# A change to a kernel

A Trainium2 kernel in raw Bass. Each change is traced through the code before it is run; then its result is given, and at the end why.

## The inputs

The reference program's inputs, by name, type and shape:

~~~text
L0_attn_x: float32 [4, 512, 128]
L0_attn_gamma: float32 [128]
L0_attn_beta: float32 [128]
L0_attn_Wg: float32 [128, 128]
L0_attn_bg: float32 [128]
L0_attn_Wc: float32 [128, 128]
L0_attn_bc: float32 [128]
L0_ffn_Wfc_s: float32 [128, 512]
L0_ffn_bfc_s: float32 [512]
L0_ffn_Wproj_s: float32 [512, 128]
L0_ffn_bproj_s: float32 [128]
L0_ffn_Wr: float32 [128, 8]
L0_ffn_Wfc: float32 [8, 128, 512]
L0_ffn_bfc: float32 [8, 512]
L0_ffn_Wproj: float32 [8, 512, 128]
L0_ffn_bproj: float32 [8, 128]
~~~

## The kernel

This version passes the check below. Parts that the changes do not touch are left out, as marked.

~~~python
from contextlib import ExitStack, contextmanager
import concourse.bass as bass
from concourse import mybir
F32 = mybir.dt.float32
F16 = mybir.dt.float16
I32 = mybir.dt.int32
ALU = mybir.AluOpType
ACT = mybir.ActivationFunctionType
AX = mybir.AxisListType
ds = bass.ds
P = 128
NB, T_SEQ, C = 4, 512, 128
N = NB * T_SEQ
NT = N // P
TG = T_SEQ // P
E = 8
HID = 512
J = HID // P
U = 4
G = -(-((2 * N + E * (P - 1)) // P) // U) * U
K = 2
KN = K * N
NC = K * NT
BODIES = G // U
AHEAD = 24
EPS = 1e-5
X_SCALE = 1024.0
TOP = 2.0 ** 14
TINY = 2.0 ** -40
BIG = 1e30
LAYERS = 2
assert G % U == 0 and C == P
def macaron(nc, x_in, gamma, beta, wg, bg, wc, bc, wfc_s, bfc_s, wproj_s, bproj_s, wr, wfc, bfc, wproj, bproj, out):
    x_rows = x_in.rearrange("b (t p) c -> p (b t) c", p=P)
    out_rows = out.rearrange("b (t p) c -> p (b t) c", p=P)
    xsplit_dram = [nc.dram_tensor(f"xsplit_{i}", (N, 2 * C), F16, kind="Internal").ap() for i in range(LAYERS)]
    routed_dram = [nc.dram_tensor(f"routed_{i}", (KN + G * P, C), F32, kind="Internal").ap() for i in range(LAYERS)]
    with ExitStack() as ctx:
        def sb(name, shape, dt=F32):
            return ctx.enter_context(nc.sbuf_tensor(name, shape, dt))
        def sem(name):
            return ctx.enter_context(nc.semaphore(name))
        ps = ctx.enter_context(nc.psum_tensor("ps", [P, 8 * 512], F32))
        def bank(b, n=512):
            return ps[:, b * 512:b * 512 + n]
        xs = sb("xs", [P, N])
        xn = sb("xn", [P, N])
        xsplit = sb("xsplit", [P, NT, 2, C], F16)
        xT = sb("xT", [P, 2, N], F16)
        xT32 = xT[:, :, :].bitcast(F32)
        wraw = sb("wraw", [P, 2 * (E + 1) * HID])
        w1raw = wraw[:, 0:(E + 1) * HID].rearrange("p (e h) -> p e h", e=E + 1)
        w2raw = wraw[:, (E + 1) * HID:].rearrange("p (e j c) -> p e j c", e=E + 1, j=J)
        w1 = sb("w1", [P, E + 1, 2, HID], F16)
        w2 = sb("w2", [P, E + 1, J, 2, C], F16)
        w1f = w1[:, :, :, :].rearrange("p e s h -> p (e s h)")
        w2f = w2[:, :, :, :, :].rearrange("p e j s c -> p (e j s c)")
        wr_raw = sb("wr_raw", [P, E])
        wr16 = sb("wr16", [P, 2, E], F16)
        b1rows = sb("b1rows", [(E + 1) * J, P])
        b1_all = sb("b1_all", [P, E * HID])
        b1T = sb("b1T", [P, (E + 1) * J])
        b2rows = sb("b2rows", [E + 1, C])
        w_att_raw = sb("w_att_raw", [P, 2, C])
        w_att = sb("w_att", [P, 2, C])
        cols = sb("cols", [P, 4])
        half_bg = sb("half_bg", [P, 1])
        ident = sb("ident", [P, P])
        ident16 = sb("ident16", [P, P], F16)
        before = sb("before", [P, P], F16)
        ones16 = sb("ones16", [P, P], F16)
        ones_row = sb("ones_row", [4, P])
        rank8 = sb("rank8", [P, E])
        lane = sb("lane", [P, P], F16)
        slot_tile = sb("slot_tile", [P, G], F16)
        pair_no = sb("pair_no", [P, NC], F16)
        own_lane = sb("own_lane", [P, 1])
        carry = sb("carry", [P, E * NT])
        spare_row = sb("spare_row", [P, G])
        minus_half = sb("minus_half", [P, K, TG])
        bn = sb("bn", [P, NT, 6])
        moments = sb("moments", [P, NT, 2])
        veps = sb("veps", [P, NT])
        rstd = sb("rstd", [P, NT])
        att_v = sb("att_v", [P, 3, NT])
        att_q = sb("att_q", [P, 2, NT])
        att_r = sb("att_r", [P, 2, NT])
        peak = sb("peak", [P, 6])
        peak_max = sb("peak_max", [4, 1])
        peak_diag = sb("peak_diag", [4, 4])
        peak_all = sb("peak_all", [P, 6])
        bound = sb("bound", [P, 8])
        pow2 = sb("pow2", [P, 8])
        inv = sb("inv", [P, 8])
        scale_w = sb("scale_w", [P, 8])
        un = sb("un", [P, 8])
        logits = sb("logits", [P, NT, E])
        logits2 = sb("logits2", [P, NT, E])
        pick = sb("pick", [P, 3, NT * E])
        best = sb("best", [P, K, NT])
        top_rank = sb("top_rank", [P, NT])
        chosen = sb("chosen", [P, K, NT, E])
        gap = sb("gap", [P, NT])
        gap_tanh = sb("gap_tanh", [P, NT])
        gate = sb("gate", [P, K, NT])
        gate_un = sb("gate_un", [P, K, NT])
        gates = sb("gates", [P, NT, E + 1])
        gates_k = sb("gates_k", [P, K, NT, E])
        gatesT = sb("gatesT", [E + 1, N])
        used = sb("used", [P, E * NT], F16)
        upto = sb("upto", [P, E * NT])
        ahead = sb("ahead", [P, E * NT], F16)
        total = sb("total", [P, E], F16)
        tiles_i = sb("tiles_i", [P, 2, E], I32)
        tiles = sb("tiles", [P, E])
        tile_end = sb("tile_end", [P, E])
        tile_start = sb("tile_start", [P, E])
        ones8 = sb("ones8", [P, E])
        slot_of = sb("slot_of", [P, E * NT])
        slot_k = sb("slot_k", [P, K, NT * E])
        slot = sb("slot", [P, NC])
        slot_i = sb("slot_i", [P, 3, NC], I32)
        slot_g = sb("slot_g", [P, NC], F16)
        slot_p = sb("slot_p", [P, NC], F16)
        in_tile = sb("in_tile", [P, NC, G], F16)
        in_tile_id = sb("in_tile_id", [P, NC, 2, G], F16)
        held = sb("held", [P, 2, G])
        row_id = sb("row_id", [P, G])
        rt = sb("rt", [P, 5, G])
        ended = sb("ended", [P, G, E])
        gather_row = sb("gather_row", [P, G], I32)
        scatter_row = sb("scatter_row", [P, G], I32)
        tile_expert = sb("tile_expert", [P, G], I32)
        h_sh = sb("h_sh", [P, J, T_SEQ])
        hs_sh = sb("hs_sh", [P, 2, J, T_SEQ], F16)
        xg = sb("xg", [P, G * 2 * C], F16)
        in_lane = xg[:, 0:NC * P].rearrange("p (n l) -> p n l", n=NC)
        xatt = xg[:, 0:2 * N].bitcast(F32)
        routed = wraw[:, 0:K * N]
        xgT = sb("xgT", [P, 2, 2 * P], F16)
        h = h_sh[:, 0:2]
        hs = hs_sh[:, :, :, :].rearrange("p s j t -> p j s t")[:, 0:2]
        up_sum = h_sh[:, 2:4]
        y_low = sb("y_low", [P, 2, C])
        y = sb("y", [P, U, C])
        att = wraw[:, K * N:K * N + 5 * 2 * T_SEQ].rearrange("p (k b t) -> p k b t", k=5, b=2)
        normT, zt, at_, bt, ht = (att[:, k] for k in range(5))
        zh = h_sh[:, 0:2]
        x_loaded = [sem(f"x_loaded_{g}") for g in range(NB)]
        small_loaded = sem("small_loaded")
        shared_loaded = sem("shared_loaded")
        routed_loaded = sem("routed_loaded")
        consts_made = sem("consts_made")
        pool_step = sem("pool_step")
        dve_step = sem("dve_step")
        var_ready = sem("var_ready")
        rstd_ready = sem("rstd_ready")
        ln_ready = sem("ln_ready")
        ln_high = sem("ln_high")
        att_var_ready = sem("att_var_ready")
        att_rstd_ready = sem("att_rstd_ready")
        xatt_ready = sem("xatt_ready")
        peaks_ready = sem("peaks_ready")
        peaksT_ready = sem("peaksT_ready")
        peak_diag_ready = sem("peak_diag_ready")
        peaks_spread = sem("peaks_spread")
        att_w_turned = sem("att_w_turned")
        scales_ready = sem("scales_ready")
        weights_hi = sem("weights_hi")
        router_w_ready = sem("router_w_ready")
        weights_split = sem("weights_split")
        weights_low = sem("weights_low")
        xsplit_ready = sem("xsplit_ready")
        xsplit_stored = sem("xsplit_stored")
        xT_turned = sem("xT_turned")
        xT_ready = sem("xT_ready")
        logits_ready = sem("logits_ready")
        used_ready = sem("used_ready")
        rank_ready = sem("rank_ready")
        gap_ready = sem("gap_ready")
        gap_tanh_ready = sem("gap_tanh_ready")
        in_tile_ready = sem("in_tile_ready")
        pair_ids_ready = sem("pair_ids_ready")
        lane_ids_ready = sem("lane_ids_ready")
        in_lane_ready = sem("in_lane_ready")
        held_ready = sem("held_ready")
        rows_ready = sem("rows_ready")
        experts_ready = sem("experts_ready")
        gates_ready = sem("gates_ready")
        gates_turned = sem("gates_turned")
        gatesT_ready = sem("gatesT_ready")
        bias_ready = sem("bias_ready")
        bias_moved = sem("bias_moved")
        bias_added = sem("bias_added")
        sh_up = sem("sh_up")
        sh_gelu = sem("sh_gelu")
        sh_high = sem("sh_high")
        sh_split = sem("sh_split")
        sh_down = sem("sh_down")
        gathered = [sem(f"gathered_{k}") for k in range(U)]
        scattered = [sem(f"scattered_{k}") for k in range(U)]
        xg_turned = sem("xg_turned")
        xgT_ready = sem("xgT_ready")
        b1_loaded = sem("b1_loaded")
        sum_ready = sem("sum_ready")
# ... lines 206 to 226 left out
        SMALL = 10
        block = ctx.enter_context(nc.Block())
        class Steps:
            def __init__(self, eng, own_sem):
                self.eng, self.own_sem, self.count, self.moving = eng, own_sem, 0, 0
            def link(self, ins):
                ins.then_inc(self.own_sem, 1)
                self.count += 1
                self.eng.wait_ge(self.own_sem, self.moving + self.count)
            @contextmanager
            def loop(self, trips, links):
                start = self.count
                with self.eng.Fori(0, trips) as i:
                    self.moving = i * links
                    yield i
                self.moving = 0
                assert self.count == start + links, (self.count - start, links)
                self.count = start + trips * links
        @block.sync
        def _(sp):
# ... lines 247 to 258 left out
            for layer in range(LAYERS):
# ... lines 260 to 263 left out
                for k in range(U):
                    sp.wait_ge(scattered[k], 16 * BODIES * (layer + 1))
                for g in range(NB):
                    for k in range(K):
# ... lines 268 to 278 left out
        def _(pool):
# ... lines 280 to 302 left out
            def ln_rstd(layer, g):
                at = slice(g * TG, (g + 1) * TG)
                pool.wait_ge(var_ready, layer * NB + g + 1)
                steps.link(pool.tensor_scalar(veps[:, at], moments[:, at, 1], EPS, X_SCALE ** -2.0, ALU.add, ALU.mult))
                pool.tensor_tensor(rstd[:, at], veps[:, at], minus_half[:, 0], ALU.pow).then_inc(rstd_ready, 1)
            def att_rstd(g):
                at = slice(g * TG, (g + 1) * TG)
                pool.wait_ge(att_var_ready, g + 1)
                pool.tensor_tensor(att_r[:, :, at], att_q[:, :, at], minus_half[:, :, :], ALU.pow
                                   ).then_inc(att_rstd_ready, 1)
            for g in range(NB):
                ln_rstd(0, g)
            for layer in range(LAYERS):
# ... lines 316 to 319 left out
                def add_bias(g):
                    at = slice(g * T_SEQ, (g + 1) * T_SEQ)
                    pool.wait_ge(bias_moved, layer * NB + g + 1)
                    pool.tensor_tensor(xs[:, at], xs[:, at], xn[:, at], ALU.add).then_inc(bias_added, 1)
# ... lines 324 to 327 left out
                def gather(i):
                    k, n = i % U, i // U
                    if layer * BODIES + n:
                        pool.wait_ge(gathered[k], 16 * (layer * BODIES + n))
                    pool.indirect_dma_start(
                        out=xg[:, i * 2 * C:(i + 1) * 2 * C], out_offset=None, in_=xsplit_dram[layer][:, :],
                        in_offset=bass.IndirectOffsetOnAxis(ap=gather_row[:, i:i + 1], axis=0),
                    ).then_inc(gathered[k], 16)
# ... lines 336 to 359 left out
        def _(act):
# ... lines 361 to 370 left out
            def ln_hi(layer, g):
                act.wait_ge(ln_ready, layer * NB + g + 1)
                act.copy(xsplit[:, g * TG:(g + 1) * TG, 0, :],
                         xn[:, g * T_SEQ:(g + 1) * T_SEQ].rearrange("p (t c) -> p t c", c=C)).then_inc(ln_high, 1)
            def move_xT(layer, g):
                act.wait_ge(xT_turned, layer * NB + g + 1)
                act.copy(xT32[:, :, g * (T_SEQ // 2):(g + 1) * (T_SEQ // 2)],
                         bank(4 + g % 2).rearrange("p (s t) -> p s t", s=2)).then_inc(xT_ready, 1)
            for g in range(NB):
                ln_hi(0, g)
                if g:
                    move_xT(0, g - 1)
            move_xT(0, NB - 1)
            for layer in range(LAYERS):
                def sh_act(g, j):
                    act.wait_ge(sh_up, layer * NB * J + g * J + j + 1)
                    act.activation(h_sh[:, j, :], bank(j), ACT.Gelu_apprx_tanh, scale=un[:, 0:1],
                                   bias=b1T[:, E * J + j:E * J + j + 1]).then_inc(sh_gelu, 1)
                def sh_hi(g, j):
                    if j < J - layer:
                        act.wait_ge(sh_gelu, layer * NB * J + g * J + j + 1)
                        act.activation(hs_sh[:, 0, j, :], h_sh[:, j, :], ACT.Identity,
                                       scale=scale_w[:, 2:3]).then_inc(sh_high, 1)
                def high_weights(which, q):
                    e = slice(q * E // NB, (q + 1) * E // NB)
                    act.wait_ge(scales_ready, 1)
                    if which == 0:
                        act.activation(w1[:, e, 0, :], w1raw[:, e], ACT.Identity,
                                       scale=scale_w[:, 4:5]).then_inc(weights_hi, 1)
                    else:
                        act.activation(w2[:, e, :, 0, :], w2raw[:, e], ACT.Identity,
                                       scale=scale_w[:, 5:6]).then_inc(weights_hi, 1)
                for j in range(3):
                    sh_act(0, j)
                    if j:
                        sh_hi(0, j - 1)
                act.wait_ge(gap_ready, layer + 1)
                act.activation(gap_tanh[:, :], gap[:, :], ACT.Tanh, scale=un[:, 5:6]).then_inc(gap_tanh_ready, 1)
                sh_act(0, 3)
                sh_hi(0, 2)
                sh_hi(0, 3)
                def move_gates(g):
                    act.wait_ge(gates_turned, layer * NB + g + 1)
                    act.copy(gatesT[:, g * T_SEQ:(g + 1) * T_SEQ], bank((7, 5, 5, 4)[g])[0:E + 1, :]
                             ).then_inc(gatesT_ready, 1)
                def move_bias(g):
                    act.wait_ge(bias_ready, layer * NB + g + 1)
                    act.copy(xn[:, g * T_SEQ:(g + 1) * T_SEQ], bank((4, 7, 7, 5)[g])).then_inc(bias_moved, 1)
                for g in (0, 2):
                    move_gates(g)
                    move_gates(g + 1)
                    move_bias(g)
                    move_bias(g + 1)
                for g in range(1, NB):
                    sh_act(g, 0)
                    for j in range(J):
                        if j + 1 < J:
                            sh_act(g, j + 1)
                        sh_hi(g, j)
                    if layer == 0 and g <= 2:
                        for q in range(NB):
                            high_weights(g - 1, q)
                def gelu(i, par):
                    act.wait_ge(sum_ready, layer * G + i + 1)
                    act.activation(h[:, par, :], up_sum[:, par, :], ACT.Gelu_apprx_tanh).then_inc(gelu_ready, 1)
                def high(i, par):
                    act.wait_ge(h_slots_turned, layer * G + i + 1)
                    act.activation(hs[:, par, 0, :], bank(2 + par), ACT.Identity,
                                   scale=scale_w[:, 6:7]).then_inc(high_ready, 1)
                def move_low(i, par):
                    act.wait_ge(down_ready, layer * G + i + 1)
                    act.copy(y_low[:, par, :], bank(4 + par)[:, C:2 * C]).then_inc(y_low_ready, 1)
                gelu(0, 0)
                gelu(1, 1)
                high(0, 0)
                with act.Fori(0, BODIES - 1) as n:
                    for k in range(U):
                        gelu(n * U + k + 2, k % 2)
                        high(n * U + k + 1, (k + 1) % 2)
                        move_low(n * U + k, k % 2)
                for i in range(G - U, G):
                    if i + 2 < G:
                        gelu(i + 2, i % 2)
                    if i + 1 < G:
                        high(i + 1, (i + 1) % 2)
                    move_low(i, i % 2)
                if layer == 0:
                    for s in range(1, NB + 4):
                        b, par = s - 1, (s - 1) % 2
                        if s <= NB:
                            act.wait_ge(xatt_ready, b + 1)
                            act.wait_ge(att_rstd_ready, b + 1)
                            for t in range(b * TG, (b + 1) * TG):
                                ins = act.activation(xn[:, t * C:(t + 1) * C], xatt[:, t * C:(t + 1) * C],
                                                     ACT.Identity, scale=att_r[:, 1, t:t + 1])
                            ins.then_inc(norm_ready, 1)
                        if s >= 4:
                            move_xT(1, s - 4)
                        if s <= NB:
                            act.wait_ge(norm_turned, b + 1)
                            act.activation(normT[:, par], bank(0), ACT.Identity, scale=cols[:, 0:1],
                                           bias=cols[:, 1:2]).then_inc(normT_ready, 1)
                            act.wait_ge(gates_in, b + 1)
                            if b >= 2:
                                act.wait_ge(hT_ready, b - 1)
                            act.activation(zh[:, par], bank(1), ACT.Tanh, scale=0.5,
                                           bias=half_bg[:, 0:1]).then_inc(tanh_ready, 1)
                            act.wait_ge(tanh_ready, b + 1)
                            act.activation(zt[:, par], zh[:, par], ACT.Copy, scale=0.5, bias=0.5)
                            act.activation(at_[:, par], zh[:, par], ACT.Copy, scale=-0.5,
                                           bias=0.5).then_inc(z_ready, 1)
                        if 3 <= s < NB + 3:
                            ln_hi(1, s - 3)
        @block.vector
        def _(dve):
            steps = Steps(dve, dve_step)
            regs = [dve.alloc_register(f"dve_expert_{k}") for k in range(U)]
            link = steps.link
            def add_stats(g):
                for t in range(g * TG, (g + 1) * TG):
                    ins = dve.bn_stats(bn[:, t, :], xs[:, t * C:(t + 1) * C])
                link(ins)
                for t in range(g * TG, (g + 1) * TG):
                    ins = dve.bn_aggr(moments[:, t, :], bn[:, t, :])
                return ins
            def normalize(dst, factor, g):
                for t in range(g * TG, (g + 1) * TG):
                    ins = dve.tensor_scalar(dst[:, t * C:(t + 1) * C], xs[:, t * C:(t + 1) * C], moments[:, t, 0:1],
                                            factor[:, t:t + 1], ALU.subtract, ALU.mult)
                return ins
            def ln_norm(layer, g):
                dve.wait_ge(rstd_ready, layer * NB + g + 1)
                normalize(xn, rstd, g).then_inc(ln_ready, 1)
            def ln_low(layer, g):
                dve.wait_ge(ln_high, layer * NB + g + 1)
                dve.tensor_tensor(xsplit[:, g * TG:(g + 1) * TG, 1, :],
                                  xn[:, g * T_SEQ:(g + 1) * T_SEQ].rearrange("p (t c) -> p t c", c=C),
                                  xsplit[:, g * TG:(g + 1) * TG, 0, :], ALU.subtract).then_inc(xsplit_ready, 1)
            def spread_peaks(n, first, rnd):
                dve.wait_ge(peaksT_ready, rnd)
                link(dve.tensor_reduce(peak_max[0:n, :], bank(7)[0:n, 0:P], AX.X, ALU.max))
                dve.tensor_scalar(peak_diag[0:n, 0:n], ident[0:n, 0:n], peak_max[0:n, 0:1], None,
                                  ALU.mult).then_inc(peak_diag_ready, 1)
                dve.wait_ge(peaks_spread, rnd)
                dve.tensor_copy(peak_all[:, first:first + n], bank(7, n))
                link(dve.tensor_copy(bound[:, first:first + n], bank(7, n)))
            def scales(c, n, u):
                at = slice(c, c + n)
                link(dve.scalar_tensor_tensor(bound[:, c + 2:c + 3], bound[:, c:c + 1], float(P), peak_all[:, 2:3],
                                              ALU.mult, ALU.add))
                link(dve.tensor_scalar(pow2[:, at].bitcast(I32), bound[:, at].bitcast(I32), 0x7F800000, None,
                                       ALU.bitwise_and))
                link(dve.tensor_scalar(pow2[:, at], pow2[:, at], TINY, None, ALU.max))
                dve.tensor_scalar(un[:, u:u + 1], pow2[:, c:c + 1], 1.0 / (TOP * X_SCALE), None, ALU.mult)
                dve.scalar_tensor_tensor(un[:, u + 1:u + 2], pow2[:, c + 2:c + 3], TOP ** -2.0, pow2[:, c + 1:c + 2],
                                         ALU.mult, ALU.mult)
                link(dve.reciprocal(inv[:, at], pow2[:, at]))
                link(dve.tensor_scalar(scale_w[:, at], inv[:, at], TOP, None, ALU.mult))
# ... lines 529 to 548 left out
            def split_shared():
                for raw, hi, lo, col in ((w1raw[:, E], w1[:, E, 0], w1[:, E, 1], 0),
                                         (w2raw[:, E], w2[:, E, :, 0], w2[:, E, :, 1], 1)):
                    link(dve.tensor_scalar(hi, raw, scale_w[:, col:col + 1], None, ALU.mult))
                    ins = dve.scalar_tensor_tensor(lo, raw, scale_w[:, col:col + 1], hi, ALU.mult, ALU.subtract)
                ins.then_inc(weights_split, 1)
            def routed_scales():
                spread_peaks(2, 4, 2)
                scales(4, 3, 2)
                dve.memset(pick[:, 2, 0:1], 0.0).then_inc(scales_ready, 1)
            def choose(k, src):
                v = [pick[:, n, :].rearrange("p (t e) -> p t e", e=E) for n in range(2)]
                ranks = rank8[:, :].unsqueeze(1).broadcast_to([P, NT, E])
                link(dve.tensor_reduce(best[:, k, :], src, AX.X, ALU.max))
                link(dve.tensor_tensor(v[0], src, best[:, k, :].unsqueeze(2).broadcast_to([P, NT, E]), ALU.is_equal))
                link(dve.tensor_tensor(v[1], v[0], ranks, ALU.mult))
                link(dve.tensor_reduce(top_rank[:, :], v[1], AX.X, ALU.max))
                link(dve.tensor_tensor(chosen[:, k], ranks, top_rank[:, :].unsqueeze(2).broadcast_to([P, NT, E]),
                                       ALU.is_equal))
            def sh_lo(layer, g, j):
                if layer and j == J - 1:
                    dve.wait_ge(sh_gelu, layer * NB * J + g * J + j + 1)
                    link(dve.tensor_scalar(hs_sh[:, 0, j, :], h_sh[:, j, :], scale_w[:, 2:3], None, ALU.mult))
                else:
                    dve.wait_ge(sh_high, layer * NB * J + g * (J - layer) + j + 1)
                dve.scalar_tensor_tensor(hs_sh[:, 1, j, :], h_sh[:, j, :], scale_w[:, 2:3], hs_sh[:, 0, j, :],
                                         ALU.mult, ALU.subtract).then_inc(sh_split, 1)
            def sh_add(layer, g):
                at = slice(g * T_SEQ, (g + 1) * T_SEQ)
                dve.wait_ge(bias_added, layer * NB + g + 1)
                dve.wait_ge(sh_down, layer * NB + g + 1)
                dve.scalar_tensor_tensor(xs[:, at], bank(4 + g % 2), un[:, 4:5], xs[:, at], ALU.mult, ALU.add)
            def low_weights(which, q):
                e = slice(q * E // NB, (q + 1) * E // NB)
                dve.wait_ge(weights_hi, which * NB + q + 1)
                if which == 0:
                    return dve.scalar_tensor_tensor(w1[:, e, 1, :], w1raw[:, e], scale_w[:, 4:5], w1[:, e, 0, :],
                                                    ALU.mult, ALU.subtract)
                return dve.scalar_tensor_tensor(w2[:, e, :, 1, :], w2raw[:, e], scale_w[:, 5:6], w2[:, e, :, 0, :],
                                                ALU.mult, ALU.subtract)
# ... lines 589 to 618 left out
                sh_lo(layer, 0, 0)
                dve.wait_ge(rank_ready, layer + 1)
                link(dve.tensor_scalar(tiles_i[:, 0, :], bank(6)[:, P:P + E], float(P - 1), None, ALU.add))
                link(dve.tensor_scalar(tiles_i[:, 1, :], tiles_i[:, 0, :], 7, None, ALU.logical_shift_right))
                link(dve.tensor_copy(tiles[:, :], tiles_i[:, 1, :]))
                link(dve.tensor_tensor_scan(tile_end[:, :], ones8[:, :], tiles[:, :], 0.0, ALU.mult, ALU.add))
                link(dve.tensor_tensor(tile_start[:, :], tile_end[:, :], tiles[:, :], ALU.subtract))
                link(dve.scalar_tensor_tensor(slot_of[:, :].rearrange("p (e t) -> p e t", e=E),
                                              tile_start[:, :].unsqueeze(2).broadcast_to([P, E, NT]), float(P),
                                              bank(6, P).rearrange("p (e t) -> p e t", e=E), ALU.mult, ALU.add))
                sk = [slot_k[:, k, :].rearrange("p (t e) -> p t e", e=E) for k in range(K)]
                for k in range(K):
                    ins = dve.tensor_tensor(sk[k], chosen[:, k], slot_of[:, :].rearrange("p (e t) -> p t e", e=E),
                                            ALU.mult)
                link(ins)
                for k in range(K):
                    ins = dve.tensor_reduce(slot[:, k * NT:(k + 1) * NT], sk[k], AX.X, ALU.add)
                link(ins)
                link(dve.tensor_copy(slot_i[:, 0, :], slot[:, :]))
                dve.tensor_scalar(slot_i[:, 1, :], slot_i[:, 0, :], 7, None, ALU.logical_shift_right)
                link(dve.tensor_scalar(slot_i[:, 2, :], slot_i[:, 0, :], P - 1, None, ALU.bitwise_and))
                dve.tensor_copy(slot_g[:, :], slot_i[:, 1, :])
                link(dve.tensor_copy(slot_p[:, :], slot_i[:, 2, :]))
                dve.tensor_tensor(in_tile[:, :, :], slot_tile[:, :].unsqueeze(1).broadcast_to([P, NC, G]),
                                  slot_g[:, :].unsqueeze(2).broadcast_to([P, NC, G]), ALU.is_equal
                                  ).then_inc(in_tile_ready, 1)
                sh_lo(layer, 0, 1)
                dve.wait_ge(in_tile_ready, layer + 1)
                dve.tensor_scalar(in_tile_id[:, :, 1, :], in_tile[:, :, :], own_lane[:, 0:1], None, ALU.mult
                                  ).then_inc(lane_ids_ready, 1)
                for half in range(2):
                    at = slice(half * NC // 2, (half + 1) * NC // 2)
                    dve.tensor_tensor(in_lane[:, at, :], lane[:, :].unsqueeze(1).broadcast_to([P, NC // 2, P]),
                                      slot_p[:, at].unsqueeze(2).broadcast_to([P, NC // 2, P]), ALU.is_equal
                                      ).then_inc(in_lane_ready, 1)
                    sh_lo(layer, 0, 2 + half)
                dve.wait_ge(held_ready, layer + 1)
                link(dve.tensor_copy(held[:, :, :].rearrange("p s g -> p (s g)"), bank(6, 2 * G)))
                link(dve.scalar_tensor_tensor(row_id[:, :], held[:, 0, :], float(P), held[:, 1, :], ALU.mult, ALU.add))
                link(dve.tensor_scalar(rt[:, 0, :], row_id[:, :], -float(P), None, ALU.add))
                dve.tensor_scalar(rt[:, 1, :], rt[:, 0, :], float(N), -float(N), ALU.is_ge, ALU.mult)
                link(dve.scalar_tensor_tensor(rt[:, 2, :], rt[:, 0, :], 0.0, spare_row[:, :], ALU.is_lt, ALU.mult))
                dve.tensor_tensor(scatter_row[:, :], rt[:, 0, :], rt[:, 2, :], ALU.add)
                link(dve.tensor_tensor(rt[:, 3, :], rt[:, 0, :], rt[:, 1, :], ALU.add))
                dve.tensor_scalar(gather_row[:, :], rt[:, 3, :], 0.0, None, ALU.max).then_inc(rows_ready, 1)
                link(dve.tensor_tensor(ended[:, :, :], slot_tile[:, :].unsqueeze(2).broadcast_to([P, G, E]),
                                       tile_end[:, :].unsqueeze(1).broadcast_to([P, G, E]), ALU.is_ge))
                link(dve.tensor_reduce(rt[:, 4, :], ended[:, :, :], AX.X, ALU.add))
                dve.tensor_scalar(tile_expert[:, :], rt[:, 4, :], float(E - 1), None, ALU.min
                                  ).then_inc(experts_ready, 1)
            def make_gates(layer):
                dve.wait_ge(gap_tanh_ready, layer + 1)
                dve.tensor_scalar(gate[:, 0, :], gap_tanh[:, :], -0.25, 0.25, ALU.mult, ALU.add)
                link(dve.tensor_scalar(gate[:, 1, :], gap_tanh[:, :], 0.25, 0.25, ALU.mult, ALU.add))
                for k in range(K):
                    ins = dve.tensor_tensor(gates_k[:, k], chosen[:, k],
                                            gate[:, k, :].unsqueeze(2).broadcast_to([P, NT, E]), ALU.mult)
                link(ins)
                dve.tensor_tensor(gates[:, :, 0:E], gates_k[:, 0], gates_k[:, 1], ALU.add).then_inc(gates_ready, 1)
            def routed_tiles(layer):
                def move_xg(i, par):
                    dve.wait_ge(xg_turned, layer * G + i + 1)
                    dve.tensor_copy(xgT[:, par, :], bank(6 + par, P).bitcast(F16)).then_inc(xgT_ready, 1)
                def add_b1(i, par, e):
                    dve.wait_ge(up_ready, layer * G + i + 1)
                    dve.scalar_tensor_tensor(up_sum[:, par, :], bank(par), un[:, 2:3], b1_all[:, ds(e * HID, HID)],
                                             ALU.mult, ALU.add).then_inc(sum_ready, 1)
                def expert_regs(first, n):
                    dve.load(regs[0:n], tile_expert[0:1, ds(first, n)])
                    return [dve.snap(r, min_val=0, max_val=E - 1) for r in regs[0:n]]
                def low(i, par):
                    dve.wait_ge(high_ready, layer * G + i + 1)
                    dve.scalar_tensor_tensor(hs[:, par, 1, :], bank(2 + par), scale_w[:, 6:7], hs[:, par, 0, :],
                                             ALU.mult, ALU.subtract).then_inc(split_ready, 1)
                def sum_y(i, k, sent):
                    if sent is not None:
                        dve.wait_ge(scattered[k], 16 * sent)
                    dve.wait_ge(y_low_ready, layer * G + i + 1)
                    dve.tensor_tensor(y[:, k, :], bank(4 + k % 2, C), y_low[:, k % 2, :], ALU.add).then_inc(y_ready, 1)
                def body(n, sent):
                    last = isinstance(n, int) and n == BODIES - 1
                    e = expert_regs(n * U + 2, U - 2 if last else U)
                    for k in range(U):
                        i = n * U + k
                        if not last or k + 2 < U:
                            add_b1(i + 2, k % 2, e[k])
                        if not last or k + 1 < U:
                            low(i + 1, (k + 1) % 2)
                        sum_y(i, k, sent)
                        if not last:
                            move_xg(i + 4, k % 2)
                if layer == 0:
                    dve.wait_ge(b1_loaded, 16)
                e = expert_regs(0, 2)
                move_xg(0, 0)
                move_xg(1, 1)
                add_b1(0, 0, e[0])
                move_xg(2, 0)
                add_b1(1, 1, e[1])
                low(0, 0)
                move_xg(3, 1)
                body(0, layer * BODIES if layer else None)
                with dve.Fori(1, BODIES - 1) as n:
                    body(n, layer * BODIES + n)
                body(BODIES - 1, layer * BODIES + BODIES - 1)
            def combine(layer, g):
                dve.wait_ge(routed_back[g], 16 * K * (layer + 1))
                for k in range(K):
                    for t in range(g * TG, (g + 1) * TG):
                        at = slice(t * C, (t + 1) * C)
                        ins = dve.scalar_tensor_tensor(xs[:, at], routed[:, k * N + t * C:k * N + (t + 1) * C],
                                                       gate_un[:, k, t:t + 1], xs[:, at], ALU.mult, ALU.add)
                    if k == 0:
                        link(ins)
                return ins
            def att_stats(g):
                at = slice(g * TG, (g + 1) * TG)
                link(add_stats(g))
                dve.tensor_scalar(att_q[:, 0, at], moments[:, at, 1], EPS, None, ALU.add)
                link(dve.tensor_scalar(att_v[:, 0, at], moments[:, at, 1], EPS, None, ALU.add))
                link(dve.reciprocal(att_v[:, 1, at], att_v[:, 0, at]))
                link(dve.tensor_tensor(att_v[:, 2, at], moments[:, at, 1], att_v[:, 1, at], ALU.mult))
                dve.tensor_scalar(att_q[:, 1, at], att_v[:, 2, at], EPS, None, ALU.add).then_inc(att_var_ready, 1)
            def gru():
                for s in range(NB + 4):
                    if 1 <= s <= NB:
                        dve.wait_ge(att_rstd_ready, s)
                        normalize(xatt, att_r[:, 0], s - 1).then_inc(xatt_ready, 1)
                    if 2 <= s < NB + 2:
                        b, par = s - 2, s % 2
                        dve.wait_ge(cand_in, b + 1)
                        dve.wait_ge(z_ready, b + 1)
                        if b >= 2:
                            dve.wait_ge(h_turned, b - 1)
                        link(dve.scalar_tensor_tensor(bt[:, par], bank(2), cols[:, 3:4], zt[:, par],
                                                      ALU.add, ALU.mult))
                        dve.tensor_tensor_scan(ht[:, par], at_[:, par], bt[:, par], 0.0, ALU.mult,
                                               ALU.add).then_inc(hT_ready, 1)
                    if s < NB:
                        link(combine(0, s))
                        att_stats(s)
                    if 3 <= s < NB + 3:
                        ln_norm(1, s - 3)
                    if 2 <= s < NB + 2:
                        b = s - 2
                        dve.wait_ge(h_turned, b + 1)
                        dve.wait_ge(x_sum_ready, b + 1)
                        link(dve.tensor_tensor(xs[:, b * T_SEQ:(b + 1) * T_SEQ], bank(3),
                                               xs[:, b * T_SEQ:(b + 1) * T_SEQ], ALU.add))
                        add_stats(b).then_inc(var_ready, 1)
                    if 3 <= s < NB + 3:
                        ln_low(1, s - 3)
            def routed_peaks():
                dve.wait_ge(routed_loaded, 32)
                dve.tensor_reduce(peak[:, 4:5], w1raw[:, 0:E].rearrange("p e h -> p (e h)"), AX.X, ALU.max,
                                  apply_absolute_value=True)
                dve.tensor_reduce(peak[:, 5:6], w2raw[:, 0:E].rearrange("p e j c -> p (e j c)"), AX.X, ALU.max,
                                  apply_absolute_value=True).then_inc(peaks_ready, 1)
            dve.wait_ge(consts_made, 1)
            for g in range(NB):
                dve.wait_ge(x_loaded[g], 16)
# ... lines 780 to 800 left out
        def _(pe):
            def transpose_peaks(n, first, rnd):
                pe.wait_ge(peaks_ready, rnd)
                pe.transpose(bank(7)[0:n, 0:P], peak[:, first:first + n], ident[:, :]).then_inc(peaksT_ready, 1)
                pe.wait_ge(peak_diag_ready, rnd)
                pe.matmul(bank(7, n), ones_row[0:n, :], peak_diag[0:n, 0:n], start=True,
                          stop=True).then_inc(peaks_spread, 1)
            def three(out, wh, wl, xh, xl, first, last):
                pe.matmul(out, wh, xh, start=first, stop=False, skip_group_check=True)
                pe.matmul(out, wh, xl, start=False, stop=False, skip_group_check=True)
                return pe.matmul(out, wl, xh, start=False, stop=last, skip_group_check=True)
            regs = [pe.alloc_register(f"expert_{k}") for k in range(U + 3)]
            pe.wait_ge(consts_made, 1)
            def prepare_weights():
                transpose_peaks(4, 0, 1)
                pe.wait_ge(small_loaded, 16 * (SMALL + 1))
                pe.transpose(bank(0, (E + 1) * J), b1rows[:, :], ident[0:(E + 1) * J, 0:(E + 1) * J])
                pe.transpose(bank(1)[:, 0:C], w_att_raw[:, 0], ident[:, :])
                pe.transpose(bank(1)[:, C:2 * C], w_att_raw[:, 1], ident[:, :]).then_inc(att_w_turned, 1)
            def turn_x(layer, g):
                pe.wait_ge(xsplit_ready, layer * NB + g + 1)
                if g >= 2:
                    pe.wait_ge(xT_ready, layer * NB + g - 1)
                for s in range(2):
                    for t in range(TG):
                        ins = pe.transpose(bank(4 + g % 2).bitcast(F16)[:, s * T_SEQ + t * P:s * T_SEQ + (t + 1) * P],
                                           xsplit[:, g * TG + t, s, :], ident16[:, :])
                ins.then_inc(xT_turned, 1)
            def router(layer, g):
                pe.wait_ge(xT_ready, layer * NB + g + 1)
                for t in range(g * TG, (g + 1) * TG):
                    at = slice(t * 2 * E, (t + 1) * 2 * E)
                    pe.matmul(bank(7)[:, at], xT[:, 0, t * P:(t + 1) * P], wr16[:, :, :].rearrange("p s e -> p (s e)"),
                              start=True, stop=False)
                    ins = pe.matmul(bank(7)[:, at], xT[:, 1, t * P:(t + 1) * P],
                                    wr16[:, :, :].rearrange("p s e -> p (s e)"), start=False, stop=True)
                ins.then_inc(logits_ready, 1)
# ... lines 838 to 843 left out
            for layer in range(LAYERS):
                def sh_first(g, j):
                    three(bank(j), w1[:, E, 0, j * P:(j + 1) * P], w1[:, E, 1, j * P:(j + 1) * P],
                          xT[:, 0, g * T_SEQ:(g + 1) * T_SEQ], xT[:, 1, g * T_SEQ:(g + 1) * T_SEQ], True, True
                          ).then_inc(sh_up, 1)
                def sh_second(g, j):
                    pe.wait_ge(sh_split, layer * NB * J + g * J + j + 1)
                    for t in range(TG):
                        hh, hl = (hs_sh[:, s, j, t * P:(t + 1) * P] for s in range(2))
                        ins = three(bank(4 + g % 2)[:, t * C:(t + 1) * C], hh, hl, w2[:, E, j, 0], w2[:, E, j, 1],
                                    j == 0 and t == 0, j == J - 1)
                    if j == J - 1:
                        ins.then_inc(sh_down, 1)
                def turn_gates(g, b):
                    for t in range(TG):
                        ins = pe.transpose(bank(b)[0:E + 1, t * P:(t + 1) * P], gates[:, g * TG + t, :], ident[:, :])
                    ins.then_inc(gates_turned, 1)
                def gate_biases(g, b):
                    pe.wait_ge(gatesT_ready, layer * NB + g + 1)
                    for t in range(TG):
                        ins = pe.matmul(bank(b)[:, t * P:(t + 1) * P],
                                        gatesT[:, (g * TG + t) * P:(g * TG + t + 1) * P], b2rows[:, :], start=True,
                                        stop=True)
                    ins.then_inc(bias_ready, 1)
                def held_pairs():
                    pe.wait_ge(pair_ids_ready, layer + 1)
                    pe.wait_ge(lane_ids_ready, layer + 1)
                    for n in range(NC):
                        if n % (NC // 2) == 0:
                            pe.wait_ge(in_lane_ready, layer * 2 + n // (NC // 2) + 1)
                        ins = pe.matmul(bank(6, 2 * G), in_lane[:, n, :], in_tile_id[:, n].rearrange("p s g -> p (s g)"),
                                        start=(n == 0), stop=(n == NC - 1))
                    ins.then_inc(held_ready, 1)
# ... lines 877 to 895 left out
                for g in range(NB):
                    if g == 1:
                        pe.wait_ge(bias_moved, layer * NB + NB)
                    if layer == 0 and g == 1:
                        transpose_peaks(2, 4, 2)
                    for j in range(J):
                        if g == 0 and j == 1:
                            held_pairs()
                        sh_second(g, j)
                        if g + 1 < NB:
                            sh_first(g + 1, j)
                def turn(i, k, sent):
                    pe.wait_ge(gathered[k % U], 16 * (layer * BODIES + sent))
                    for s in range(2):
                        ins = pe.transpose(bank(6 + k % 2, P).bitcast(F16)[:, s * P:(s + 1) * P],
                                           xg[:, ds(i * 2 * C + s * C, C)], ident16[:, :])
                    ins.then_inc(xg_turned, 1)
                def up(i, par, e):
                    pe.wait_ge(xgT_ready, layer * G + i + 1)
                    wh, wl = (w1f[:, ds(e * (2 * HID) + s * HID, HID)] for s in range(2))
                    xh, xl = xgT[:, par, 0:P], xgT[:, par, P:2 * P]
                    pe.matmul(bank(par), xh, wh, start=True, stop=False)
                    pe.matmul(bank(par), xl, wh, start=False, stop=False)
                    pe.matmul(bank(par), xh, wl, start=False, stop=True).then_inc(up_ready, 1)
                def turn_h(i, par):
                    pe.wait_ge(gelu_ready, layer * G + i + 1)
                    for j in range(J):
                        ins = pe.transpose(bank(2 + par)[:, j * P:(j + 1) * P], h[:, par, j * P:(j + 1) * P],
                                           ident[:, :])
                    ins.then_inc(h_slots_turned, 1)
                def down(i, par, e):
                    pe.wait_ge(split_ready, layer * G + i + 1)
                    for j in range(J):
                        hh, hl = (hs[:, par, s, j * P:(j + 1) * P] for s in range(2))
                        at = e * (2 * HID) + j * 2 * C
                        pe.matmul(bank(4 + par, 2 * C), hh, w2f[:, ds(at, 2 * C)], start=(j == 0), stop=False,
                                  skip_group_check=True)
                        ins = pe.matmul(bank(4 + par, C), hl, w2f[:, ds(at, C)], start=False, stop=(j == J - 1),
                                        skip_group_check=True)
                    ins.then_inc(down_ready, 1)
                def expert_regs(first, n, regs):
                    pe.load(regs[0:n], tile_expert[0:1, ds(first, n)])
                    return [pe.snap(r, min_val=0, max_val=E - 1) for r in regs[0:n]]
                pe.wait_ge(experts_ready, layer + 1)
                if layer == 0:
                    pe.wait_ge(weights_low, 1)
                e = expert_regs(0, 3, regs)
                turn(0, 0, 1)
                turn(1, 1, 1)
                up(0, 0, e[0])
                turn(2, 2, 1)
                up(1, 1, e[1])
                turn_h(0, 0)
                turn(3, 3, 1)
                up(2, 0, e[2])
                with pe.Fori(0, BODIES - 1) as n:
                    e = expert_regs(n * U, U + 3, regs)
                    for k in range(U):
                        turn_h(n * U + k + 1, (k + 1) % 2)
                        down(n * U + k, k % 2, e[k])
                        turn(n * U + k + 4, k, n + 2)
                        up(n * U + k + 3, (k + 1) % 2, e[k + 3])
                e = expert_regs(G - U, U, regs)
                for k in range(U):
                    i = G - U + k
                    if i + 1 < G:
                        turn_h(i + 1, (k + 1) % 2)
                    down(i, k % 2, e[k])
                    if i + 3 < G:
                        up(i + 3, (k + 1) % 2, e[k + 3])
                if layer == 0:
                    for s in range(1, NB + 4):
                        b, par = s - 1, (s - 1) % 2
                        if s >= 4:
                            turn_x(1, s - 4)
                        if s <= NB:
                            pe.wait_ge(norm_ready, b + 1)
                            for t in range(TG):
                                ins = pe.transpose(bank(0)[:, t * P:(t + 1) * P],
                                                   xn[:, b * T_SEQ + t * C:b * T_SEQ + (t + 1) * C], ident[:, :])
                            ins.then_inc(norm_turned, 1)
                        if s >= 4:
                            router(1, s - 4)
                        if s <= NB:
                            pe.wait_ge(normT_ready, b + 1)
                            if b:
                                pe.wait_ge(hT_ready, b)
                            pe.matmul(bank(1), w_att[:, 0], normT[:, par], start=True, stop=True).then_inc(gates_in, 1)
                            pe.matmul(bank(2), w_att[:, 1], normT[:, par], start=True, stop=True).then_inc(cand_in, 1)
                        if 2 <= s < NB + 2:
                            b, par = s - 2, s % 2
                            pe.wait_ge(hT_ready, b + 1)
                            if b:
                                pe.wait_ge(var_ready, NB + b)
                            for t in range(TG):
                                ins = pe.transpose(bank(3)[:, t * P:(t + 1) * P], ht[:, par, t * P:(t + 1) * P],
                                                   ident[:, :])
                            ins.then_inc(h_turned, 1)
_INS = ["L0_attn_x", "L0_attn_gamma", "L0_attn_beta", "L0_attn_Wg", "L0_attn_bg", "L0_attn_Wc", "L0_attn_bc",
        "L0_ffn_Wfc_s", "L0_ffn_bfc_s", "L0_ffn_Wproj_s", "L0_ffn_bproj_s", "L0_ffn_Wr", "L0_ffn_Wfc", "L0_ffn_bfc",
        "L0_ffn_Wproj", "L0_ffn_bproj"]
def kernel(**inputs):
    import numpy as np
    import concourse.bacc as bacc
    from concourse.bass_utils import run_bass_kernel_spmd
    nc = bacc.Bacc("TRN2", target_bir_lowering=False, num_devices=1)
    arrays, args = {}, []
    for name in _INS:
        a = np.ascontiguousarray(inputs[name])
        arrays[f"in_{name}"] = a
        args.append(nc.dram_tensor(f"in_{name}", a.shape, mybir.dt.from_np(a.dtype), kind="ExternalInput").ap())
    out = nc.dram_tensor("out_x", (NB, T_SEQ, C), F32, kind="ExternalOutput").ap()
    macaron(nc, *args, out)
    r = run_bass_kernel_spmd(nc, [arrays], core_ids=[0])
    return r.results[0]["out_x"]
~~~

## The check

Each version is built for the chip and then run in the instruction-level simulator with its race detector on. The run must end, and the outputs must be finite and agree with the reference within bounds. A version can fail by a data race, a semaphore race, a deadlock, NaN or inf, wrong values, a read of memory that it has not written, or a refusal by the build. The simulator fills memory that was never written with NaN and refuses most reads of bytes that still belong to an earlier tile.

## Change 1, to the kernel above

~~~diff
--- before.py
+++ after.py
@@ -16,7 +16,7 @@
 E = 8
 HID = 512
 J = HID // P
-U = 4
+U = 8
 G = -(-((2 * N + E * (P - 1)) // P) // U) * U
 K = 2
 KN = K * N
@@ -138,6 +138,7 @@
         xatt = xg[:, 0:2 * N].bitcast(F32)
         routed = wraw[:, 0:K * N]
         xgT = sb("xgT", [P, 2, 2 * P], F16)
+        xgT32 = xgT[:, :, :].bitcast(F32)
         h = h_sh[:, 0:2]
         hs = hs_sh[:, :, :, :].rearrange("p s j t -> p j s t")[:, 0:2]
         up_sum = h_sh[:, 2:4]
@@ -433,6 +434,9 @@
                 def gelu(i, par):
                     act.wait_ge(sum_ready, layer * G + i + 1)
                     act.activation(h[:, par, :], up_sum[:, par, :], ACT.Gelu_apprx_tanh).then_inc(gelu_ready, 1)
+                def move_xg(i, par):
+                    act.wait_ge(xg_turned, layer * G + i + 1)
+                    act.copy(xgT32[:, par, :], bank(6 + par, P)).then_inc(xgT_ready, 1)
                 def high(i, par):
                     act.wait_ge(h_slots_turned, layer * G + i + 1)
                     act.activation(hs[:, par, 0, :], bank(2 + par), ACT.Identity,
@@ -440,20 +444,27 @@
                 def move_low(i, par):
                     act.wait_ge(down_ready, layer * G + i + 1)
                     act.copy(y_low[:, par, :], bank(4 + par)[:, C:2 * C]).then_inc(y_low_ready, 1)
+                move_xg(0, 0)
+                move_xg(1, 1)
                 gelu(0, 0)
+                move_xg(2, 0)
                 gelu(1, 1)
                 high(0, 0)
+                move_xg(3, 1)
                 with act.Fori(0, BODIES - 1) as n:
                     for k in range(U):
+                        high(n * U + k + 1, (k + 1) % 2)
                         gelu(n * U + k + 2, k % 2)
-                        high(n * U + k + 1, (k + 1) % 2)
                         move_low(n * U + k, k % 2)
+                        move_xg(n * U + k + 4, k % 2)
                 for i in range(G - U, G):
+                    if i + 1 < G:
+                        high(i + 1, (i + 1) % 2)
                     if i + 2 < G:
                         gelu(i + 2, i % 2)
-                    if i + 1 < G:
-                        high(i + 1, (i + 1) % 2)
                     move_low(i, i % 2)
+                    if i + 4 < G:
+                        move_xg(i + 4, i % 2)
                 if layer == 0:
                     for s in range(1, NB + 4):
                         b, par = s - 1, (s - 1) % 2
@@ -676,9 +687,6 @@
                 link(ins)
                 dve.tensor_tensor(gates[:, :, 0:E], gates_k[:, 0], gates_k[:, 1], ALU.add).then_inc(gates_ready, 1)
             def routed_tiles(layer):
-                def move_xg(i, par):
-                    dve.wait_ge(xg_turned, layer * G + i + 1)
-                    dve.tensor_copy(xgT[:, par, :], bank(6 + par, P).bitcast(F16)).then_inc(xgT_ready, 1)
                 def add_b1(i, par, e):
                     dve.wait_ge(up_ready, layer * G + i + 1)
                     dve.scalar_tensor_tensor(up_sum[:, par, :], bank(par), un[:, 2:3], b1_all[:, ds(e * HID, HID)],
@@ -705,18 +713,12 @@
                         if not last or k + 1 < U:
                             low(i + 1, (k + 1) % 2)
                         sum_y(i, k, sent)
-                        if not last:
-                            move_xg(i + 4, k % 2)
                 if layer == 0:
                     dve.wait_ge(b1_loaded, 16)
                 e = expert_regs(0, 2)
-                move_xg(0, 0)
-                move_xg(1, 1)
                 add_b1(0, 0, e[0])
-                move_xg(2, 0)
                 add_b1(1, 1, e[1])
                 low(0, 0)
-                move_xg(3, 1)
                 body(0, layer * BODIES if layer else None)
                 with dve.Fori(1, BODIES - 1) as n:
                     body(n, layer * BODIES + n)
@@ -953,7 +955,7 @@
                     for k in range(U):
                         turn_h(n * U + k + 1, (k + 1) % 2)
                         down(n * U + k, k % 2, e[k])
-                        turn(n * U + k + 4, k, n + 2)
+                        turn(n * U + k + 4, k + 4, n + 1 + (k + 4) // U)
                         up(n * U + k + 3, (k + 1) % 2, e[k + 3])
                 e = expert_regs(G - U, U, regs)
                 for k in range(U):
@@ -961,6 +963,8 @@
                     if i + 1 < G:
                         turn_h(i + 1, (k + 1) % 2)
                     down(i, k % 2, e[k])
+                    if i + 4 < G:
+                        turn(i + 4, k + 4, BODIES)
                     if i + 3 < G:
                         up(i + 3, (k + 1) % 2, e[k + 3])
                 if layer == 0:
~~~

### Trace

1. The hunks, in order.
   - `U = 8`: touches `G`, `BODIES`, the `gathered` and `scattered` lists, the slots of `y`, and the register lists.
   - `xgT32`: a 32-bit view of `xgT`.
   - ACT gains `move_xg`: reads banks 6 and 7, writes `xgT`, waits `xg_turned`, increments `xgT_ready`.
   - ACT prologue, loop and tail gain `move_xg`, and `high` now precedes `gelu`.
   - DVE loses its `move_xg`, in definition, body and prologue.
   - PE loop: `turn(n * U + k + 4, k + 4, n + 1 + (k + 4) // U)`.
   - PE tail: a new `turn(i + 4, k + 4, BODIES)` for `i + 4 < G`.

2. Constants. (4096 + 1016) // 128 = 39, rounded up to a multiple of 8, gives `G` = 40. With 4 it was also 40, so `spare_row`, `in_tile`, `held` and the `bank(6, 2 * G)` width of 80 keep their sizes. `BODIES` goes from 10 to 5, and 5 × 8 = 40 satisfies the assert.

3. Space and semaphores. `y` grows from 2048 to 4096 bytes per partition. Adding all the visible tensors (`wraw` 36864, `w1` and `w2` 18432 each, `xg` 20480, `b1_all` 16384, seven of 8192, the rest) gives about 201.5 thousand bytes. The Trainium skill's SBUF page gives about 208 KiB usable, 212992 bytes, so more than 10 KiB remains. Eight more semaphores bring the named ones to around a hundred, against the 256 on the core, of which some are reserved.

4. Do the register lists still fit their indices? PE allocates `U + 3` = 11. In the loop `expert_regs(n * U, U + 3, regs)` at n = 3 reads tiles 24..34, and `up(n * U + k + 3, ..., e[k + 3])` uses e[10] at k = 7, tile 34. The tail reads 32..39, and `e[k + 3]` stops at e[7]. DVE allocates 8: body n reads 8n + 2 .. 8n + 9, which at n = 3 is 26..33, and the last body reads 6, tiles 34..39. Indices hold. Whether 11 registers in one `pe.load`, with the address expressions of a body twice as long, meet a builder limit is not shown; the Trainium skill does not say.

5. Gather counts. Does each `turn` wait for its own tile? Tile i increments `gathered[i % 8]` to 16 × (layer × 5 + i // 8 + 1). Prologue tiles 0..3 use k = 0..3 and sent 1. Loop n = 0, k = 0: tile 4, semaphore 4, sent 1. k = 3: tile 7, semaphore 7, sent 1. k = 4: tile 8, `k % U` = 0, sent 2. n = 3, k = 7: tile 35, semaphore 3, sent 5. Tail: tiles 36..39, semaphores 4..7, sent 5. All agree, each tile is turned exactly once, and `bank(6 + k % 2, P)` with k + 4 keeps the tile's parity. `gather` waits for the previous count on its semaphore before adding another 16, so no wait is met by mixed increments.

6. Scatter side. `sum_y` waits `scattered[k]` ≥ 16 × (layer × 5 + n) before reusing `y[:, k]`: n earlier trips of that slot, correct. The sync engine waits 16 × `BODIES` × (layer + 1) on all eight. The scatter loop itself lies in the left-out Pool lines, and nothing is assumed about it.

7. ACT move operands. `bank(6 + par, P)` is [128, 128] fp32, and `xgT32[:, par, :]` is 256 fp16 viewed as 128 fp32: equal shapes, PSUM to SBUF, legal for ScalarE. The 256 transposed fp16 fill all 128 words, with even unit-step runs, so nothing unwritten is read. Does an fp32 copy preserve packed pairs? A word is an fp32 NaN or inf only if bits 30..23 are all ones, which needs an fp16 exponent of 31. Normalised values times 1024 stay at most about 1024 × sqrt(128) = 11585, so all halves are finite. Words whose upper half is nearly zero are fp32 subnormals; the skill's activation-table page reports results matching its evaluation steps bitwise on subnormals for the functions tested. Even a flush would lose a low-part pair in most cases. `up` reads the same bytes as fp16 through `xgT`. Closed.

8. Who protects `xgT[:, par]` from `move_xg(i)` while `up(i - 2)` reads it? PE order is turn 0, turn 1, up 0, turn 2, up 1, turn_h 0, turn 3, up 2; then per trip turn_h(i+1), down(i), turn(i+4), up(i+3). So `turn(i)` always follows `up(i - 2)`, and the skill's TensorE page says matmuls complete in program order. The `xg_turned` increment therefore covers it.

9. Does `turn(i + 2)` overwrite bank 6 or 7 before ACT has read tile i? It follows `up(i)`, which waits `xgT_ready` ≥ layer × 40 + i + 1, now incremented only by ACT and in tile order. For tile 39 `up(39)` waits for 40, so the later `router(1, ...)` writes to bank 7 are covered too. Before the phase, DVE reads of bank 6 (`held`) precede `experts_ready`, which PE awaits. The DVE reads of bank 7 in `spread_peaks` precede `scales_ready`, which leads through the ACT high halves and the DVE low halves toward `weights_low`; its increment is in left-out lines.

10. Waits lost with the DVE block. DVE no longer waits `xg_turned`. Does its `xatt` write over `xg` still follow the last `turn`? DVE's `add_b1(39)` waits for `up_ready` 40, and `up(39)` follows `turn(39)` on PE. Covered. In the DVE body `sum_y(i)` is now directly followed by `add_b1(i + 3)`, which writes `up_sum` and reads neither `y` nor `y_low`; no dependence arises.

11. The swap of `high` and `gelu`. `gelu(i + 2)` overwrites `h[:, par]` of tile i, whose reader `turn_h(i)` was awaited by `high(i)` one trip earlier. `high(i + 1)` overwrites `hs` of tile i − 1; its wait on `turn_h(i + 1)` follows `down(i - 1)` on PE, which had waited for DVE's `low(i - 1)`. `add_b1(i + 2)` waits `up(i + 2)`, after `turn_h(i)`, after `gelu(i)`. `down(i)` reusing bank 4 + par waits for `low(i)`, issued on DVE's FIFO behind `sum_y(i - 2)`. All intact.

12. Can the longer ACT chain close a cycle? Prologue: moves 0 and 1 need turns 0 and 1; gelu 0 needs up 0; move 2 needs turn 2, behind up 0; gelu 1 needs up 1; high 0 needs turn_h 0; move 3 needs turn 3; up 2 needs move 2. No backward need. Trip i: high(i+1) needs gelu(i+1), earlier; gelu(i+2) needs up(i+2), hence move(i+2), two trips earlier; move_low(i) needs down(i), hence low(i), one trip earlier; move(i+4) needs turn(i+4), behind down(i) only. up(i+3) needs move(i+3), previous trip. DVE's low(i+1) needs high(i+1), and its sum_y(i) needs move_low(i). Acyclic. ACT moves tiles 0..3, 4..35, and 36..39 in the tail: 40.

13. Weighing. No printed line yields a race, a miscounted wait or a cycle. The riskiest new access is ACT's write to `xgT32[:, par, :]`, closed by `act.wait_ge(xg_turned, layer * G + i + 1)` with PE order behind it. What remains is register pressure in the doubled PE body and the unseen Pool loop. The forecast is a pass.

Verdict before the run: it passes the check (chance of passing: 77 in 100).

### Result

The version passed the check.

## Why change 1 passed

A near version deadlocked:

~~~text
DeadlockException: Deadlock detected!
simulate(): machine quiescent with 17 timeline(s) still parked — deadlock:
  core 0 I-1154: parked on SemWait { wait: SyncWait { sync_type: semaphore, id: 174, ant_name: Some("h_slots_turned"), wait_mode: sem_ge_imm, wait_value: Some(36), wait_reg: None }, receive_overhead_ns: 8 }
  core 0 I-516: parked on SemWait { wait: SyncWait { sync_type: semaphore, id: 181, ant_name: Some("y_ready"), wait_mode: sem_ge_imm, wait_value: Some(35), wait_reg: None }, receive_overhead_ns: 8 }
[cut]
~~~

From that version to this one:

~~~diff
--- before.py
+++ after.py
@@ -455,13 +455,15 @@
                     for k in range(U):
                         high(n * U + k + 1, (k + 1) % 2)
+                        gelu(n * U + k + 2, k % 2)
                         move_low(n * U + k, k % 2)
-                        gelu(n * U + k + 2, k % 2)
                         move_xg(n * U + k + 4, k % 2)
                 for i in range(G - U, G):
                     if i + 1 < G:
                         high(i + 1, (i + 1) % 2)
-                    move_low(i, i % 2)
                     if i + 2 < G:
                         gelu(i + 2, i % 2)
+                    move_low(i, i % 2)
+                    if i + 4 < G:
+                        move_xg(i + 4, i % 2)
                 if layer == 0:
                     for s in range(1, NB + 4):
@@ -954,5 +956,5 @@
                         turn_h(n * U + k + 1, (k + 1) % 2)
                         down(n * U + k, k % 2, e[k])
-                        turn(n * U + k + 4, k, n + 2)
+                        turn(n * U + k + 4, k + 4, n + 1 + (k + 4) // U)
                         up(n * U + k + 3, (k + 1) % 2, e[k + 3])
                 e = expert_regs(G - U, U, regs)
@@ -962,4 +964,6 @@
                         turn_h(i + 1, (k + 1) % 2)
                     down(i, k % 2, e[k])
+                    if i + 4 < G:
+                        turn(i + 4, k + 4, BODIES)
                     if i + 3 < G:
                         up(i + 3, (k + 1) % 2, e[k + 3])
~~~

The riskiest point is the count of tiles turned and moved. The PE loop runs `BODIES - 1` = 4 trips of 8, so `turn(n * U + k + 4, ...)` reaches tiles 4 to 35. The prologue adds 0 to 3. Tiles 36 to 39 come only from the tail: `if i + 4 < G: turn(i + 4, k + 4, BODIES)` on PE and the matching `move_xg(i + 4, i % 2)` on ACT. With both, `xgT_ready` reaches 40 per layer, as `up` needs.

The near version has neither tail line, so 36 tiles are moved. In its tail PE runs `turn_h(33)`, `down(32)`, `up(35)`, then `turn_h(34)`, `down(33)`, and stops at `up(36)`, which waits for `xgT_ready` 37. `turn_h(35)` is never issued: `h_slots_turned` stays at 35, and `high(35)` waits for 36, as I-1154 shows. `down(34)` is never issued either, so `y_ready` stays at 34, and a waiter for 35, likely Pool's scatter, is I-516. The PE wait on `xgT_ready` is inferred; the message is cut before it.

The swap of `gelu` and `move_low` in the same hunk forms no cycle in the printed order. The deciding rule, that a wait needs its increments, comes from the code and the message.

On a chip. No chip run of this version is shown, and a pass in the simulator leaves that open.

The trace in hindsight. The forecast was right. Step 12 decided it with "ACT moves tiles 0..3, 4..35, and 36..39 in the tail: 40", and step 5 with "each tile is turned exactly once"; both recount, and they are what the near version lacks.

Step 12 is false in "behind down(i) only": `turn(i+4)` also follows `turn_h(i+1)` and `up(i+2)` on PE and waits on `gathered`. The first two come earlier on PE; the gather is issued by Pool in left-out lines, so only the pass shows that it closes no cycle in the simulator. The other numbers recount, 201516 bytes included.

Step 7's "in most cases" is a guess about subnormal words. Steps 6 and 9 touch left-out lines: the Pool scatter and the increment of `weights_low`. The result settles the register-list doubt of step 4 for the build, and the Pool doubt for the simulator only.

To carry over. When the unroll factor grows while the lookahead stays at 4 tiles, count for each producer (here `turn` and `move_xg`) the tiles covered by prologue, loop and tail, and compare the sum with the consumer's last wait.
